# A change to a kernel

A Trainium2 kernel in raw Bass. Each change is traced through the code before it is run; then its result is given, and at the end why.

## The inputs

From the reference program:

~~~python
kernel_name = 'mk_conv_seq_d2_conv_nhwc768_r4_295d19'
~~~

The reference program's inputs, by name, type and shape:

~~~text
x: float32 [1, 48, 48, 192]
L0_conv_qkv_w: float32 [192, 576]
L0_conv_qkv_b: float32 [576]
L0_conv_proj_w: float32 [192, 192]
L0_conv_proj_b: float32 [192]
L0_conv_rel_pos_h: float32 [95, 16]
L0_conv_rel_pos_w: float32 [95, 16]
L0_conv_ln1_g: float32 [192]
L0_conv_ln1_b: float32 [192]
L0_conv_ln2_g: float32 [192]
L0_conv_ln2_b: float32 [192]
L0_conv_mlp_w1: float32 [192, 768]
L0_conv_mlp_b1: float32 [768]
L0_conv_mlp_w2: float32 [768, 192]
L0_conv_mlp_b2: float32 [192]
L1_conv_g1: float32 [192]
L1_conv_be1: float32 [192]
L1_conv_g2: float32 [192]
L1_conv_be2: float32 [192]
L1_conv_w1: float32 [8, 24, 24, 2]
L1_conv_b1: float32 [8, 24, 2]
L1_conv_w2: float32 [8, 24, 24, 2]
L1_conv_b2: float32 [8, 24, 2]
L1_conv_fc1_w: float32 [192, 768]
L1_conv_fc1_b: float32 [768]
L1_conv_fc2_w: float32 [768, 192]
L1_conv_fc2_b: float32 [192]
~~~

## The kernel

This version passes the check below. Parts that the changes do not touch are left out, as marked.

~~~python
from contextlib import ExitStack
import concourse.bass as bass
from concourse import mybir
F32 = mybir.dt.float32
F16 = mybir.dt.float16
ALU = mybir.AluOpType
ACT = mybir.ActivationFunctionType
AX = mybir.AxisListType.X
ds = bass.ds
S = 48
N = S * S
C = 192
C2 = C // 2
NH = 12
HD = C // NH
SCALE = HD ** -0.5
T = 96
NT = N // T
CT = 4
NC = NT // CT
CW = CT * T
HID = 4 * C
HM = HID // 128
KT = N // 128
QW = 2 * CW
# ... lines 26 to 34 left out
OR = 6
# ... lines 36 to 43 left out
KG = 5
# ... lines 45 to 51 left out
EPS = 1e-5
WS = 256.0
# ... lines 54 to 56 left out
def wait_used(eng, sem, count):
    if not (isinstance(count, int) and count <= 0):
        eng.wait_ge(sem, count)
def norm_stats(dve, nc, src, stats, mv, rstd, sem, n):
    dve.nop(nofuse=True)
    for t in range(CT):
        ins = nc.vector.bn_stats(stats[:, t, :], src[:, t, :])
    ins.then_inc(sem["stats"], 1)
    dve.wait_ge(sem["stats"], n + 1)
    dve.nop(nofuse=True)
    for t in range(CT):
        ins = nc.vector.bn_aggr(mv[:, t, :], stats[:, t, :])
    ins.then_inc(sem["mean"], 1)
    dve.wait_ge(sem["mean"], n + 1)
    nc.vector.tensor_scalar(rstd[:, 0, :], mv[:, :, 1], EPS, None, ALU.add).then_inc(sem["var"], 1)
def norm_chunk(dve, nc, src, stats, mv, rstd, dst, sem, n, dst_free, beside_root=lambda: None):
    norm_stats(dve, nc, src, stats, mv, rstd, sem, n)
    beside_root()
    dve.wait_ge(sem["rstd"], n + 1)
    dst_free()
    for t in range(CT):
        ins = nc.vector.tensor_scalar(dst[:, t, :], src[:, t, :], mv[:, t, 0:1], rstd[:, 1, t:t + 1],
                                      ALU.subtract, ALU.mult)
    ins.then_inc(sem["out"], 1)
def norm_root(pool, nc, rstd, sem, n):
    pool.wait_ge(sem["var"], n + 1)
    nc.gpsimd.tensor_tensor(rstd[:, 1, :], rstd[:, 0, :], rstd[:, 2, :], ALU.pow).then_inc(sem["rstd"], 1)
def build(nc, d, out):
    ctx = ExitStack()
    with ctx:
# ... lines 87 to 90 left out
        def norm_sems(name):
            return {k: sem(f"{name}_{k}") for k in ("stats", "mean", "var", "rstd", "out")}
        kq_d = nc.dram_tensor("kq_d", (2, 2, C, N), F16).ap()
        qw_d = nc.dram_tensor("qw_d", (2, C, N), F16).ap()
# ... lines 95 to 99 left out
        with ExitStack() as r:
            khl = sb("khl", [C2, 2, 4, 2, CW], F16, r)
# ... lines 102 to 111 left out
        gain = [sb(f"gain{i}", [C2, 2]) for i in range(3)]
        shift = [sb(f"shift{i}", [C2, 2]) for i in range(3)]
# ... lines 114 to 128 left out
        xh2 = [sb(f"xh{i}", [T, CT, C]) for i in range(2)]
        stats = sb("stats", [T, CT, 6])
        mv = sb("mv", [T, CT, 2])
        rstd = sb("rstd", [T, 3, CT])
        khlw = sb("khlw", [C2, 2, 2, 2, CW], F16)
# ... lines 134 to 138 left out
        with ExitStack() as r:
            rel = [sb(f"rel{i}", [2 * S, S, S], F32, r) for i in range(2)]
            rel_hi = [sb(f"rel_hi{i}", [2 * S, S, S], F16, r) for i in range(2)]
            xnt = [sb(f"xnt{i}", [C2 + 1, 2, CW], F32, r) for i in range(2)]
            xnk = [sb(f"xnk{i}", [C2 + 1, 2, CW], F32, r) for i in range(2)]
# ... lines 144 to 146 left out
        with ExitStack() as r:
            x1 = sb("x1", [T, NT, C], F32, r)
            xnt_all = sb("xnt_all", [C2, NC, 2, 2, CW], F16, r)
            r3 = sb("r3", [T, NT, C], F32, r)
# ... lines 151 to 166 left out
        with ExitStack() as r:
            v_ext = sb("v_ext", [128, 2, KT, 32], F32, r)
            prob = sb("prob", [128, 4, QW], F32, r)
            o_sb = sb("o_sb", [128, 2, CW], F32, r)
            w_up_f = [sb(f"w_up_f{i}", [C2, 2, HID], F32, r) for i in range(2)]
            w_dn_f = [sb(f"w_dn_f{i}", [128, HM, C], F32, r) for i in range(2)]
        with ExitStack() as r:
            hid_f = sb("hid_f", [128, HM, CW], F32, r)
# ... lines 175 to 183 left out
        hid = sb("hid", [128, HM, 2, CW], F16)
# ... lines 185 to 188 left out
        xnt_f = sb("xnt_f", [C2, 2, CW])
        f_in = sb("f_in", [2 * S, 2, KG * C + FPAD])
        at_t = sb("at_t", [C2 + 1, 2, CW])
        ps = ctx.enter_context(nc.psum_tensor("ps", [128, 8, 512], F32))
# ... lines 193 to 260 left out
        ln2 = norm_sems("ln2")
        t2_ps = sem("t2_ps")
        xn2_ok = sem("xn2_ok")
        up0 = {k: sem(f"mlp0_{k}") for k in ("up_ps", "act", "hi", "lo", "dn_ps", "sum")}
        up1 = {k: sem(f"mlp1_{k}") for k in ("up_ps", "act", "hi", "lo", "dn_ps", "sum")}
# ... lines 266 to 287 left out
        iw_ps = sem("iw_ps")
        x3_ok = sem("x3_ok")
# ... lines 290 to 292 left out
        ln4 = norm_sems("ln4")
        t4_ps = sem("t4_ps")
        xn4_ok = sem("xn4_ok")
# ... lines 296 to 300 left out
        def load(eng, dst, src):
            eng.dma_start(dst, src, allow_slow_non_contiguous=True).then_inc(consts, 16)
            NCONST[0] += 16
        def load_weights(eng):
            load(eng, w_proj[C2:C2 + 1, 1, :], d["L0_conv_proj_b"].rearrange("(o c) -> o c", o=1))
            load(eng, w_proj[0:C2, :, :], d["L0_conv_proj_w"].rearrange("(k p) n -> p k n", p=C2))
            for i, bu in enumerate(("L0_conv_mlp_b1", "L1_conv_fc1_b")):
                load(eng, b_up[i][:, :], d[bu].rearrange("(m p) -> p m", p=128))
            load(eng, gain[1][:, :], d["L0_conv_ln2_g"].rearrange("(k p) -> p k", p=C2))
            load(eng, shift[1][:, :], d["L0_conv_ln2_b"].rearrange("(k p) -> p k", p=C2))
            load(eng, gain[2][:, :], d["L1_conv_g2"].rearrange("(k p) -> p k", p=C2))
            load(eng, shift[2][:, :], d["L1_conv_be2"].rearrange("(k p) -> p k", p=C2))
            for i, nm in enumerate(("L0_conv_mlp_b2", "L1_conv_g1", "L1_conv_be1", "L1_conv_fc2_b")):
# ... lines 314 to 356 left out
        def is_at(n, head):
            return isinstance(n, int) and n == head
        def units_of(n):
            return units(is_at(n, 0), is_at(n, NH - 1))
        def flat(n):
            return [u for x in range(2 * STEPS) for u in units_of(n)[x]]
        before = [("max", 0, k) for k in range(GU)] + [("max", 1, k) for k in range(LEAD)]
# ... lines 364 to 367 left out
        def units_before(n):
            return len(before) + (0 if is_at(n, 0) else n * U_HEAD - 1)
# ... lines 370 to 373 left out
        def ring_slot(n, p, u):
            if is_at(n, NH - 1) and flat(n)[u][:2] == ("out", 1):
                return FREE_BANK
            return (len(before) + (0 if is_at(n, 0) else p * U_HEAD - 1) + u) % RING
# ... lines 378 to 382 left out
        POOL_TILES = 4
# ... lines 384 to 386 left out
        OP_ORDER = [(s, i) for tiles in (range(5), range(5, OT)) for s in (0, 2) for i in tiles]
# ... lines 388 to 400 left out
        def _(sp):
# ... lines 402 to 404 left out
            def load_q96(k, c2):
                cols = slice(2 * c2 * CW, 2 * (c2 + 1) * CW)
                for r, part in enumerate((0, 1, 0)):
                    src = (kq_d[1, part], qw_d[part])[k][:, cols].rearrange("(x m) t -> m x t", m=2 * HD)
                    dst = q96[k][2 * HD * r:2 * HD * (r + 1), :, :, cols].rearrange("p g i t -> p (g i) t")
                    sp.dma_start(dst, src).then_inc(qw_in if k else qh_in[c2], 16)
# ... lines 411 to 418 left out
            def first(dst, src):
                sp.dma_start(dst, src, allow_slow_non_contiguous=True).then_inc(first_in, 16)
# ... lines 421 to 428 left out
            first(gain[0][:, :], d["L0_conv_ln1_g"].rearrange("(k p) -> p k", p=C2))
            first(shift[0][:, :], d["L0_conv_ln1_b"].rearrange("(k p) -> p k", p=C2))
# ... lines 431 to 435 left out
            def store_kq(c, which):
                for i in which:
                    dst = kq_d[i // 2, :, (i % 2) * C2:(i % 2 + 1) * C2, c * CW:(c + 1) * CW]
                    sp.dma_start(dst.rearrange("l p t -> p l t"), khl[:, c % 2, i, :, :])\
                      .then_inc((k_out if i < 2 else q_rows_out)[c % 2], 16)
            for c in range(NC):
# ... lines 442 to 454 left out
                for i in range(2):
                    dst = qw_d[:, i * C2:(i + 1) * C2, c * CW:(c + 1) * CW]
# ... lines 457 to 462 left out
            def load_c(n, p, step=None):
                parts = [(qc[p][0:HD, :], kq_d[1, 0:1, ds(n * HD, HD), :]),
                         (kc[p][0:HD, :], kq_d[0, 0:1, ds(n * HD, HD), :])]
                for ab in range(2):
                    parts.append((qc[p][HD + ab * S:HD + (ab + 1) * S, :], rel_d[ab, ds(n, 1), :, 0, :]))
                for i, (dst, src) in enumerate(parts):
                    if step is not None:
                        sp.wait_ge(s_ps, step + i)
                    sp.dma_start(dst, src.rearrange("o p t -> (o p) t")).then_inc(c_in[p], 16)
            def load_k(n, p, step=None):
                for r, part in enumerate((0, 0, 1)):
# ... lines 474 to 478 left out
            def load_qv(n, q, b, step=None):
# ... lines 480 to 485 left out
                for r, part in enumerate((0, 1, 0)):
                    sp.dma_start(qv[r * HD:(r + 1) * HD, b, 0, :],
                                 kq_d[1, part, ds(n * HD, HD), q * QW:(q + 1) * QW]).then_inc(q_rows_in[b], 16)
                parts = []
                for i in range(3):
                    r = 3 * HD
                    parts.append((v3[r:r + 2 * R3, i, :, :], rows(0, i)))
                    r += 2 * R3
                    parts.append((v3[r:r + 2 * R3, :, i, :], rows(1, i)))
                for i, (dst, src) in enumerate(parts):
                    if step is not None:
                        wait_used(sp, s_ps, step + i + 1)
                    sp.dma_start(dst, src).then_inc(qv_in[b], 16)
# ... lines 499 to 505 left out
            def period(n, p):
                last = is_at(n, NH - 1)
                for q in range(1, NQ):
# ... lines 509 to 513 left out
                    if q == 2 and not last and not is_at(n, NH - 2):
                        load_c(n + 2, p, step + M_STEP)
                    if is_at(n, 0):
                        store_rel(3, i0=q - 1, i1=q, done=q_cols)
                    if is_at(n, 1):
                        load_mlp(q - 1, step + M_STEP + 3)
                    if is_at(n, 2) and q == 1:
                        load_weights(sp)
                    if is_at(n, 2) and q == 2:
                        load_transforms(sp)
                    if is_at(n, 3):
                        load_filters(sp, q - 1)
                    if is_at(n, 4) and q == 1:
# ... lines 527 to 531 left out
                if is_at(n, 0):
                    store_rel(3, i0=NQ - 1, done=q_cols)
                    sp.wait_ge(q_cols, LATE_STORES)
            def store_rel(s, cols=slice(0, N), i0=0, i1=H3, done=None):
                first_head = 2 * H3 * (s // 2)
                heads = rel_d[s % 2, first_head + 2 * i0:first_head + 2 * i1]
                for hl in range(2):
                    sp.dma_start(heads[:, :, hl, cols].rearrange("(i e) r t -> (e r) i t", e=2),
                                 stage[STAGE_OF[s]][hl][:, i0:i1, cols]).then_inc(done or q_out[s // 2], 16)
# ... lines 541 to 549 left out
            def load_first_c():
                for dst, src in ((qc, kq_d[1]), (kc, kq_d[0])):
                    sp.dma_start(dst[0][0:HD, :], src[0, 0:HD, :]).then_inc(c_in[0], 16)
# ... lines 553 to 557 left out
            store_rel(0, slice(0, N // 2))
            sp.wait_ge(op_lo, op_done(0, OT - 1))
            sp.dma_start(qc[0][HD:HD + S, :], stage[0][0][0:S, 0, :]).then_inc(c_in[0], 16)
            store_rel(0, slice(N // 2, N))
            sp.wait_ge(op_lo, op_done(1, OT - 1))
            sp.dma_start(qc[0][HD + S:HD + 2 * S, :], stage[2][0][0:S, 0, :]).then_inc(c_in[0], 16)
            store_rel(1, i0=0, i1=1, done=q_first)
# ... lines 565 to 570 left out
            store_rel(1, i0=1, done=q_rest)
            store_rel(2, slice(0, N // 2))
            sp.wait_ge(op_lo, op_done(3, OT - 1))
            sp.wait_ge(m_out, 16)
            store_rel(2, slice(N // 2, N))
# ... lines 576 to 601 left out
            def block0(c, more):
                if more:
                    load_xr(c + 1)
                if not is_at(c, 0):
# ... lines 606 to 622 left out
            f_load(0)
            f_load(1)
            for g in range(G):
                if g + 2 < G:
                    sp.wait_ge(fh_ps, g + 1)
                    f_load(g + 2)
                if g > 0:
                    f_store(g - 1)
# ... lines 631 to 637 stand in the diff
                sp.dma_start(out[c * CW:(c + 1) * CW, :].rearrange("(j p) c -> p j c", p=128), y_o[:, :, :])\
# ... lines 639 to 645 stand in the diff
                  .then_inc(x3t_in[c % 2], 16)
            def block1(c, more):
                if c + 2 < NC:
                    load_u2(c + 2)
                if not is_at(c, 0):
                    store_out(c - 1)
                if more:
                    to_wide_tiles(c + 1)
# ... lines 654 to 660 left out
        def _(pool):
            nc.gpsimd.memset(rstd[:, 2, :], -0.5).then_inc(exponent, 1)
# ... lines 663 to 676 left out
            norm_root(pool, nc, rstd, ln1, 0)
            norm_root(pool, nc, rstd, ln1, 1)
# ... lines 679 to 683 left out
            pool.wait_ge(ln1["rstd"], 2)
# ... lines 685 to 687 left out
            nc.gpsimd.tensor_scalar(half_of[:, 0:1], mask[:, 0:1], -1.0, 1.0, ALU.mult, ALU.add).then_inc(halves, 1)
            for c in range(NC):
                if c + 2 < NC:
                    norm_root(pool, nc, rstd, ln1, c + 2)
# ... lines 692 to 711 left out
            def split_weights(k):
                m, i, down = k // 4, k // 2 % 2, k % 2
                f, pair = (w_dn_f[i], w_dn[i]) if down else (w_up_f[i], w_up[i])
                hi, lo = (pair[:, 0, :, :], pair[:, 1, :, :]) if down else (pair[:, :, 0, :], pair[:, :, 1, :])
                if m == 0:
                    pool.wait_ge(w_mlp_in, 64)
                    nc.gpsimd.tensor_scalar(f[:, :, :], f[:, :, :], WS, None, ALU.mult).then_inc(w_scaled, 1)
# ... lines 719 to 722 left out
                else:
                    nc.gpsimd.tensor_tensor(lo, f[:, :, :], hi, ALU.subtract).then_inc(w_pair, 1)
# ... lines 725 to 745 left out
            def lo_of_hidden(c, sems, tiles=range(HM)):
                for m in tiles:
                    pool.wait_ge(sems["hi"], c * HM + m + 1)
                    nc.gpsimd.tensor_tensor(hid[:, m, 1, :], hid_f[:, m, :], hid[:, m, 0, :],
                                            ALU.subtract).then_inc(sems["lo"], 1)
            def bias_into(c, row, norm, done):
                pool.wait_ge(norm["out"], c + 1)
                x1_c = x1[:, ds(c * CT, CT), :]
                nc.gpsimd.tensor_tensor(x1_c, x1_c, rows[0:T, row:row + 1, :].to_broadcast([T, CT, C]),
                                        ALU.add).then_inc(done, 1)
            def block0(c, more):
                lo_of_hidden(c, up0, range(POOL_TILES))
                if more:
                    norm_root(pool, nc, rstd, ln2, c + 1)
                    bias_into(c + 1, 0, ln2, x1b_ok)
                if not is_at(c, 0):
                    if not more:
                        pool.wait_ge(up0["lo"], NC * HM)
                    skip(c - 1)
                if more:
                    norm_root(pool, nc, rstd, ln3, c)
                else:
                    for a in range(2):
                        pool.wait_ge(ln3["var"], NC + a)
                        nc.gpsimd.tensor_tensor(rstd[:, 1, a:CT:2], rstd[:, 0, a:CT:2], rstd[:, 2, a:CT:2],
                                                ALU.pow).then_inc(ln3["rstd"], 1)
            def skip(c):
                pool.wait_ge(h1_ok, c + 1 if c + 1 < NC else NC + 1)
                nc.gpsimd.tensor_tensor(r3[:, ds(c * CT, CT), :], h1[:, :, :], y_sb[:, :, :],
                                        ALU.add).then_inc(r3_ok, 1)
            norm_root(pool, nc, rstd, ln2, 0)
            bias_into(0, 0, ln2, x1b_ok)
            chunks(block0)
            skip(NC - 1)
            for b in range(2):
                nc.gpsimd.memset(f_in[:, b, KG * C:KG * C + FPAD], 0.0)
            nc.gpsimd.tensor_copy(f_b2[:, :, :, :], f_b2s[:, :].rearrange("p (g c) -> p g c", g=FG).unsqueeze(2)
                                  .to_broadcast([FP, FG, KG, FC])).then_inc(f_b2_ok, 1)
            nc.gpsimd.memset(f_a[:, 2 * FN:2 * FN + FPAD], 0.0).then_inc(f_pads, 1)
            def bias_into_wide(c):
                pool.wait_ge(x3t_in[c % 2], 16 * (c // 2 + 1))
                x = x3t[:, c % 2, :, :]
# ... lines 788 to 797 stand in the diff
            act.wait_ge(exponent, 1)
            nc.scalar.activation(table_in[:, :], rstd[:, 2, :], ACT.Copy)
            act.wait_ge(first_in, FIRST)
            nc.scalar.activation(w_qkv[0:C2, :, C:2 * C], w_qkv[0:C2, :, C:2 * C], ACT.Copy, scale=SCALE)
            nc.scalar.activation(w_qkv[C2:C2 + 1, 1, C:2 * C], w_qkv[C2:C2 + 1, 1, C:2 * C], ACT.Copy,
                                 scale=SCALE).then_inc(wk_ok, 1)
            def in_key_order(x):
                return x.rearrange("p (j a b) -> p a j b", j=3, b=R3)
            def gain_bias(c):
                act.wait_ge(t1_ps, c + 1)
                wait_used(act, v_ps, c - 1)
                for k in range(2):
                    ins = nc.scalar.activation(xnt[c % 2][0:C2, k, :], ps[0:C2, k, 0:CW], ACT.Identity,
                                               bias=shift[0][:, k:k + 1], scale=gain[0][:, k:k + 1])
                ins.then_inc(xnt_ok, 1)
                for k in range(2):
                    ins = nc.scalar.activation(in_key_order(xnk[c % 2][0:C2, k, :]),
                                               ps[0:C2, k, 0:CW].rearrange("p (a j b) -> p a j b", j=3, b=R3),
                                               ACT.Identity, bias=shift[0][:, k:k + 1],
                                               scale=gain[0][:, k:k + 1])
# ... lines 818 to 822 left out
            def table(i, e):
                act.wait_ge(rel_pair, i + 1)
                act.wait_ge(halves, 2)
                nc.scalar.activation(stat[i][:, :, e * S:(e + 1) * S], rel_hi[i][:, :, :], ACT.Copy,
                                     scale=half_of[:, e:e + 1]).then_inc(stat_done, 1)
            def high_parts(c, which):
                for j in which:
                    act.wait_ge(kq_ps, 4 * c + j + 1)
                    nc.scalar.activation(khl[:, c % 2, KQ_ORDER[j], 0, :], ps[0:C2, 2 + KQ_ORDER[j], 0:CW],
# ... lines 832 to 846 left out
            for tile, (s, i) in enumerate(OP_ORDER):
# ... lines 848 to 851 left out
            act.dma_start(m_d[0].rearrange("(k t) -> k t", t=128), mneg[:, :]).then_inc(m_out, 16)
            act.wait_ge(m_out, 16)
            act.dma_start(qv[QR:QR + 1, 0, :, :],
                          m_d[0:1, :].unsqueeze(1).to_broadcast([1, NV, QW])).then_inc(qv_in[0], 16)
            act.wait_ge(q_first, 32)
            act.wait_ge(q_rest, 32)
            def attn_transposed(c, bank=4):
                act.wait_ge(at_ps, c + 1)
# ... lines 860 to 872 stand in the diff
                    act.wait_ge(s_ps, n * STEPS + s + 1)
                    if not (is_at(n, 0) and s < 4):
                        act.wait_ge(pv_ps, n * PAIRS + (s - 4) // 2 + 1)
                    nc.scalar.activation(prob[:, s4(p, s), :].rearrange("p (a b) -> p a b", a=2),
                                         ps[:, 3 + 2 * (s % 2):5 + 2 * (s % 2), 0:CW],
                                         ACT.Exp).then_inc(p_ok, 1)
                    if s == 1 and not is_at(n, 0):
                        out_group(n - 1, 1 - p, NQ - 1)
                    elif s % GS == 1 and s > 1:
                        out_group(n, p, s // GS - 1)
                    if is_at(n, NH - 1):
                        if s == AT_SLOT // 2 + 1:
                            attn_transposed(0, 0)
                        if s == NORM_SLOT // 2 + 1:
                            norm_transposed(0, 0, t2_ps, xn2_ok, 0)
            def out_group(n, p, q):
# ... lines 889 to 892 left out
                elif q == 1 and not is_at(n, 0):
                    act.wait_ge(unit_ps, units_to(n, "out", -1))
                elif q == 0 and not is_at(n, 0):
                    act.wait_ge(unit_ps, units_to(n - 1, "out", 1))
                nc.scalar.activation(o_sb[:, par, :], ps[:, 7, 0:CW], ACT.Copy).then_inc(o_ok, 1)
# ... lines 898 to 903 left out
            for layer in range(2):
                ins = nc.scalar.activation(f_w[FR:FP, layer, :, 0, 0:FC], f_w[FR:FP, layer, :, 0, 0:FC], ACT.Copy,
                                           scale=-1.0)
# ... lines 907 to 910 left out
            def gelus(c, i, sems, between):
                wait_used(act, sems["lo"], c * HM)
                def hi(m):
                    act.wait_ge(sems["act"], c * HM + m + 1)
                    nc.scalar.activation(hid[:, m, 0, :], hid_f[:, m, :], ACT.Copy).then_inc(sems["hi"], 1)
                for m in range(HM):
# ... lines 917 to 919 left out
                    nc.scalar.activation(hid_f[:, m, :], ps[:, m % 2, 0:CW], ACT.Gelu,
                                         bias=b_up[i][:, m:m + 1], scale=1 / WS).then_inc(sems["act"], 1)
# ... lines 922 to 931 left out
            def block0(c, more):
                gelus(c, 0, up0, lambda: attn_transposed(c + 1) if more else None)
                if more:
                    norm_transposed(c + 1, 0, t2_ps, xn2_ok)
# ... lines 936 to 958 left out
            for g in range(G):
                act.wait_ge(f1_ps, g + 1)
                wait_used(act, f2_ps, g)
                for j in range(FG):
                    w = KG * S
                    ins = nc.scalar.activation(f_a[:, j * w:(j + 1) * w],
                                               ps[0:FP, 2 + j // 2, j % 2 * w:(j % 2 + 1) * w],
                                               ACT.Relu, bias=f_b1[:, j:j + 1])
# ... lines 967 to 972 left out
            def block1(c, more):
                gelus(c, 1, up1, lambda: None)
                if more:
                    norm_transposed(c + 1, 1, t4_ps, xn4_ok)
            norm_transposed(0, 1, t4_ps, xn4_ok)
            chunks(block1)
        @block.tensor
        def _(pe):
            def mm(o, l, r, start=True, stop=True):
                return nc.tensor.matmul(o, l, r, start=start, stop=stop)
            def mm_quarters(bank, w, l, r):
                for c in range(0, 128, 32):
                    ins = nc.tensor.matmul(ps[c:c + 32, bank, 0:w], l[:, c:c + 32], r, start=True, stop=True,
                                           tile_position=(0, c))
                return ins
# ... lines 988 to 996 stand in the diff
            pe.wait_ge(first_in, FIRST)
            def transpose_chunk(c):
                pe.wait_ge(ln1["out"], c + 1)
                wait_used(pe, xnk_ok, c)
                transposes(xh2[c % 2], 0).then_inc(t1_ps, 1)
            def warm_up(count):
                for _ in range(count):
                    mm(ps[:, 7, 0:128], ident[:, :], ident[:, :])
# ... lines 1005 to 1009 left out
            for c in range(NC):
# ... lines 1011 to 1013 left out
                for j, i in enumerate(KQ_ORDER):
# ... lines 1015 to 1021 left out
                    mm(ps[0:C2, 2 + i, 0:CW], w_qkv[0:C2, 0, col:col + C2], xn[0:C2, 0, :], stop=False)
                    mm(ps[0:C2, 2 + i, 0:CW], w_qkv[:, 1, col:col + C2], xn[:, 1, :],
# ... lines 1024 to 1034 left out
            def op_tile(s, i):
# ... lines 1036 to 1038 left out
                for j in range(OR):
                    r, bank = OR * i + j, ps[0:2 * S, 2 * (tile % 4) + j // 3, 0:9 * S]
                    if s % 2 == 0:
                        x = q96[0][:, g, :, r * S:(r + 1) * S]
                        o = bank.rearrange("p (n y) -> p n y", n=H3)[:, :, (j % 3) * S:(j % 3 + 1) * S]
                    else:
                        x = q96[1][:, g, :, :].rearrange("p i (b w h) -> p (i b) w h", b=NC, w=S)[:, :, r, :]
                        o = bank.rearrange("p (y x z) -> p y x z", y=3, z=8)[:, j % 3, :, :]
# ... lines 1047 to 1056 left out
            def ring_unit(n, p, unit, count, slot):
# ... lines 1058 to 1060 left out
                if kind == "max" and is_at(n, 0) and group == NQ and k == 0:
# ... lines 1062 to 1064 left out
                if not (isinstance(count, int) and count < RING):
                    ends = is_at(n, NH - 1) and kind == "out" and group > 0
# ... lines 1067 to 1085 left out
            def attn_transposed(c, bank=4):
                if c > 1:
                    pe.wait_ge(unit_ok, U_ALL)
                wait_used(pe, xn2_ok, 2 * c)
                transposes(attn[:, c * CT:(c + 1) * CT, :], bank).then_inc(at_ps, 1)
            def project(c, bank=6):
                pe.wait_ge(att_ok, c + 1)
                for t in range(CT):
                    for k in range(2):
                        ins = mm(ps[0:T, bank + t // 2, (t % 2) * C:(t % 2 + 1) * C],
# ... lines 1096 to 1103 stand in the diff
            pe.wait_ge(v_one, 1)
            pe.wait_ge(onehot_k_in[0], 80)
            pe.wait_ge(sel_in, 16)
            def scores(n, p, s, j):
                k0, q = (s % GS) * 128, s // GS
                if j == 0 and (s >= 2 or not is_at(n, 0)):
                    pe.wait_ge(p_ok, n * STEPS + s - 1)
                v = (2 - s % GS // 6) * 3 + 2 - s % 3
# ... lines 1112 to 1114 left out
                ins = mm_quarters(3 + 2 * (s % 2) + j, CW, ka[0:QR + 1, p, k0:k0 + 128],
                                  qv[0:QR + 1, (p + q) % 2, v, j * CW:(j + 1) * CW])
                if j == 1:
                    ins.then_inc(s_ps, 1)
            def values(n, p, s):
                q = s // GS
                pe.wait_ge(p_ok, n * STEPS + s + 2)
                if s % GS == 0 and not (is_at(n, 0) and q == 0):
                    pe.wait_ge(o_ok, n * NQ + q)
                for e in range(2):
                    for j in range(2):
                        r = 32 * (2 * e + j)
                        ins = nc.tensor.matmul(ps[r:r + 32, 7, 0:CW], v_ext[:, p, (s + e) % GS, :],
                                               prob[:, s4(p, s + e), j * CW:(j + 1) * CW],
# ... lines 1129 to 1131 left out
            def period(n, p):
                at, u = units_of(n), 0
                if is_at(n, 1):
                    pe.wait_ge(onehot_k_in[1], 80)
                pe.wait_ge(k_in[p], 48 * ((n // 2) + 1))
                def slot_units(x):
                    nonlocal u
                    if is_at(n, NH - 1):
                        if x == AT_SLOT:
                            pe.wait_ge(unit_ok, units_before(n) + u)
                            attn_transposed(0, 0)
                        if x == PROJECT_SLOT:
                            pe.wait_ge(at_one, 1)
# ... lines 1145 to 1151 stand in the diff
                for s in range(0, STEPS, 2):
                    scores(n, p, s, 0)
                    scores(n, p, s, 1)
                    slot_units(2 * s)
                    scores(n, p, s + 1, 0)
                    slot_units(2 * s + 1)
                    scores(n, p, s + 1, 1)
                    slot_units(2 * s + 2)
                    if s == 0 and not is_at(n, 0):
# ... lines 1161 to 1175 left out
            def up(c, i, sems, before_tile):
                x = chunk_of(xnt_all, c)
                def hi_products(m):
                    wait_used(pe, sems["act"], c * HM + m - 1 if m > 1 or not is_at(c, 0) else 0)
                    for k in range(2):
                        for part in range(2):
                            mm(ps[:, m % 2, 0:CW], w_up[i][:, k, part, m * 128:(m + 1) * 128], x[:, k, 0, :],
                               start=(k == 0 and part == 0), stop=False)
                def lo_products(m):
                    for k in range(2):
                        ins = mm(ps[:, m % 2, 0:CW], w_up[i][:, k, 0, m * 128:(m + 1) * 128], x[:, k, 1, :],
# ... lines 1187 to 1199 left out
            def down(c, i, sems, half_way):
                W, late = (T, (1, 3)) if i == 0 else (128, (1,))
                def hi_products(t, tiles):
                    for m in tiles:
                        for part in range(2):
                            mm(down_tile(t), hid[:, m, 0, t * W:(t + 1) * W], w_dn[i][:, part, m, :],
                               start=(m == 0 and part == 0), stop=False)
                def lo_products(t):
                    for m in range(HM):
                        ins = mm(down_tile(t), hid[:, m, 1, t * W:(t + 1) * W], w_dn[i][:, 0, m, :],
                                 start=False, stop=(m == HM - 1))
                    return ins
                apart = i == 0 and c == NC - 1
                def down_tile(t):
                    return ps[0:W, (4 if apart and t in late else 2) + t // 2, (t % 2) * C:(t % 2 + 1) * C]
                wait_used(pe, sems["sum"], c)
                for tiles in (range(HM - 2), range(HM - 2, HM - 1), range(HM - 1, HM)):
                    pe.wait_ge(sems["hi"], c * HM + tiles.stop)
                    for t in (0, 2):
                        hi_products(t, tiles)
                if i == 1:
                    half_way()
                pe.wait_ge(sems["lo"], (c + 1) * HM)
                for t in (0, 2):
                    ins = lo_products(t)
                if apart:
                    ins.then_inc(sems["dn_ps"], 1)
                if i == 0:
                    half_way()
                for t in late:
                    hi_products(t, range(HM))
                    ins = lo_products(t)
                ins.then_inc(sems["dn_ps"], 1)
# ... lines 1233 to 1238 left out
            def block0(c, more):
                def project_next():
                    if is_at(c, 0):
# ... lines 1242 to 1244 left out
                up(c, 0, up0, {2: lambda: attn_transposed(c + 1), 4: project_next} if more else {})
                if is_at(c, 0):
                    pe.wait_ge(unit_ok, U_ALL)
                down(c, 0, up0, lambda: norm_transposed(c + 1, ln2, t2_ps) if more else None)
                if c > 0:
                    if more:
# ... lines 1251 to 1257 left out
            for a in range(2):
# ... lines 1259 to 1261 left out
                stay_awake((12, 44)[a], 0, hid[:, 0, 0, :])
# ... lines 1263 to 1275 left out
            def layer1(g):
                pe.wait_ge(fx_ok, g + 1)
                wait_used(pe, fa_ok, g)
                for j in range(FG):
                    cols = slice(j % 2 * KG * S, (j % 2 + 1) * KG * S)
                    ins = mm(ps[0:FP, 2 + j // 2, cols],
                             f_w[:, 0, j, :, :].rearrange("p r c -> p (r c)")[:, 0:FP], f_x[:, j // 2, cols])
# ... lines 1283 to 1298 left out
            def inverse(g):
                pe.wait_ge(fo_ok, g + 1)
                wait_used(pe, fu_ok, g)
                for a in range(2):
                    if g == G - 1:
                        pe.wait_ge(fo_ok, G + a)
                    ins = mm(ps[0:2 * S, 6 + a, 0:FN], dft_hi[:, :], f_o[:, a, :])
                    if g == G - 1 and a == 0:
                        ins.then_inc(fi_ps, 1)
                ins.then_inc(fi_ps, 1)
# ... lines 1309 to 1313 left out
            for g in range(G):
                layer1(g)
                if g + 1 < G:
                    transform(g + 1)
                if g > 0:
                    inverse(g - 1)
                layer2(g)
            stay_awake(4, 3, hid[:, 0, 0, :])
            inverse(G - 1)
# ... lines 1323 to 1342 stand in the diff
        def _(dve):
            def norm1(c):
                dve.wait_ge(x_in[c % 2], 16 * (c // 2 + 1))
                norm_chunk(dve, nc, xin2[c % 2], stats, mv, rstd, xh2[c % 2], ln1, c,
                           lambda: wait_used(dve, t1_ps, c - 1))
            norm1(0)
            norm1(1)
            def table_parts(i):
                dve.wait_ge(rel_h16, i + 1)
                dve.wait_ge(halves, 1)
                nc.vector.scalar_tensor_tensor(out=rel_hi[i][:, :, :], in0=rel_hi[i][:, :, :],
                                               scalar=mask[:, 2:3], in1=rel[i][:, :, :],
                                               op0=ALU.mult, op1=ALU.add).then_inc(rel_pair, 1)
            for c in range(NC):
# ... lines 1357 to 1360 left out
                for j, i in enumerate(KQ_ORDER):
                    dve.wait_ge(kq_hi, 4 * c + j + 1)
                    lo, hi, x = khl[:, c % 2, i, 1, :], khl[:, c % 2, i, 0, :], ps[0:C2, 2 + i, 0:CW]
                    nc.vector.tensor_tensor(lo, x, hi, ALU.subtract).then_inc(kq_lo, 1)
# ... lines 1365 to 1370 left out
            for tile, (s, i) in enumerate(OP_ORDER):
                dve.wait_ge(op_hi, tile + 1)
                (out_hi, out_lo), x = operand_tiles(s, i)
                nc.vector.tensor_tensor(out_lo, x, out_hi, ALU.subtract).then_inc(op_lo, 1)
# ... lines 1375 to 1377 left out
            def lo_of_input(c, i):
                dve.wait_ge(x_hi, i * NC + c + 1)
                x = chunk_of(xnt_all, c)
                nc.vector.tensor_tensor(x[:, :, 1, :], xnt_f[:, :, :], x[:, :, 0, :], ALU.subtract).then_inc(x_lo, 1)
            def projected(c, bank=6, beside_root=lambda: None):
                dve.wait_ge(pr_ps, c + 1)
                dve.wait_ge(xr_in, 16 * (c + 1))
                x1_c = x1[:, ds(c * CT, CT), :]
                nc.vector.tensor_tensor(x1_c.rearrange("p (a b) c -> p a (b c)", a=2), ps[0:T, bank:bank + 2, 0:2 * C],
                                        xin[:, :, :].rearrange("p (a b) c -> p a (b c)", a=2),
                                        ALU.add).then_inc(x1_ok, 1)
                dve.wait_ge(x1_ok, c + 1)
                norm_chunk(dve, nc, x1_c, stats, mv, rstd, xh2[0], ln2, c,
                           lambda: wait_used(dve, t2_ps, c), beside_root)
            def ring_unit(n, p, unit, count, slot):
# ... lines 1393 to 1395 left out
                if kind == "max":
                    if k == 0:
                        wait_used(dve, mx_red, 0 if is_at(n, 0) and group < NQ else n * NQ + group - 2)
# ... lines 1399 to 1404 left out
                elif kind == "mt":
                    if not (is_at(n, 0) and group == 0):
                        dve.wait_ge(m_out, 16 * (n * NQ + group))
                    nc.vector.tensor_scalar(mneg[:, :], ps[0:GT, slot, 0:128], -1.0, None,
                                            ALU.mult).then_inc(unit_ok, 1)
                else:
# ... lines 1411 to 1417 left out
                    nc.vector.tensor_tensor(a.rearrange("p (h t) c -> p h t c", h=2), o[:, :, :, 0:HD],
                                            r.unsqueeze(3).to_broadcast([T, 2, CT, HD]),
                                            ALU.mult).then_inc(unit_ok, 1)
            def period(n, p):
                for u, unit in enumerate(flat(n)):
                    if is_at(n, NH - 1) and unit[:2] == ("out", 1):
                        projected(0, 0)
                    ring_unit(n, p, unit, units_before(n) + u, ring_slot(n, p, u))
            for u, unit in enumerate(before):
# ... lines 1427 to 1437 left out
            def mlp_sum(c, sems, res_ok, free):
# ... lines 1439 to 1441 left out
                nc.vector.scalar_tensor_tensor(out=y_sb[:, :, :].rearrange("p (a b) c -> p a (b c)", a=2),
                                               in0=ps[0:T, 2:4, 0:2 * C], scalar=1 / WS,
                                               in1=x1[:, ds(c * CT, CT), :].rearrange("p (a b) c -> p a (b c)", a=2),
                                               op0=ALU.mult, op1=ALU.add).then_inc(sems["sum"], 1)
            def lo_of_hidden(c, sems, tiles):
                for m in tiles:
                    dve.wait_ge(sems["hi"], c * HM + m + 1)
                    nc.vector.tensor_tensor(hid[:, m, 1, :], hid_f[:, m, :], hid[:, m, 0, :],
                                            ALU.subtract).then_inc(sems["lo"], 1)
            def last_norm():
                x1_c = x1[:, (NC - 1) * CT:NC * CT, :]
                dve.wait_ge(x1b_ok, NC)
                dve.wait_ge(r3_ok, NC - 1)
                for a in range(2):
                    dve.wait_ge(up0["dn_ps"], NC + a)
                    nc.vector.scalar_tensor_tensor(out=y_sb[:, a:CT:2, :], in0=ps[0:T, 2 + 2 * a:4 + 2 * a, a * C:(a + 1) * C],
                                                   scalar=1 / WS, in1=x1_c[:, a:CT:2, :],
                                                   op0=ALU.mult, op1=ALU.add).then_inc(up0["sum"], 1)
                    dve.wait_ge(up0["sum"], NC + a)
                    dve.nop(nofuse=True)
                    for t in (a, a + 2):
                        ins = nc.vector.bn_stats(stats[:, t, :], y_sb[:, t, :])
                    ins.then_inc(ln3["stats"], 1)
                    dve.wait_ge(ln3["stats"], NC + a)
                    dve.nop(nofuse=True)
                    for t in (a, a + 2):
                        ins = nc.vector.bn_aggr(mv[:, t, :], stats[:, t, :])
                    ins.then_inc(ln3["mean"], 1)
                    dve.wait_ge(ln3["mean"], NC + a)
                    nc.vector.tensor_scalar(rstd[:, 0, a:CT:2], mv[:, a:CT:2, 1], EPS, None,
                                            ALU.add).then_inc(ln3["var"], 1)
                    for t in (a, a + 2):
                        ins = nc.vector.scalar_tensor_tensor(out=xh2[1][:, t, :], in0=y_sb[:, t, :],
                                                             scalar=mv[:, t, 0:1], in1=rows[0:T, 1, :],
                                                             op0=ALU.subtract, op1=ALU.mult)
                    ins.then_inc(h1_mul, 1)
                    dve.wait_ge(h1_mul, NC + a)
                    dve.wait_ge(ln3["rstd"], NC + a)
                    dve.wait_ge(fw_ps, NC - 1)
                    for t in (a, a + 2):
                        ins = nc.vector.scalar_tensor_tensor(out=h1[:, t, :], in0=xh2[1][:, t, :],
                                                             scalar=rstd[:, 1, t:t + 1], in1=rows[0:T, 2, :],
                                                             op0=ALU.mult, op1=ALU.add)
                    ins.then_inc(h1_ok, 1)
            def block0(c, more):
                tiles = range(POOL_TILES, HM)
                if more:
                    projected(c + 1, 6, lambda: lo_of_hidden(c, up0, tiles))
                    lo_of_input(c + 1, 0)
                else:
                    lo_of_hidden(c, up0, tiles)
# ... lines 1493 to 1496 left out
                norm_stats(dve, nc, y_sb, stats, mv, rstd, ln3, c)
                for t in range(CT):
                    ins = nc.vector.scalar_tensor_tensor(out=xh2[1][:, t, :], in0=y_sb[:, t, :], scalar=mv[:, t, 0:1],
                                                         in1=rows[0:T, 1, :], op0=ALU.subtract, op1=ALU.mult)
                ins.then_inc(h1_mul, 1)
                dve.wait_ge(h1_mul, c + 1)
                dve.wait_ge(ln3["rstd"], c + 1)
                wait_used(dve, fw_ps, c)
                wait_used(dve, r3_ok, c)
                for t in range(CT):
                    ins = nc.vector.scalar_tensor_tensor(out=h1[:, t, :], in0=xh2[1][:, t, :],
                                                         scalar=rstd[:, 1, t:t + 1], in1=rows[0:T, 2, :],
                                                         op0=ALU.mult, op1=ALU.add)
                ins.then_inc(h1_ok, 1)
            chunks(block0)
            def shrink(count, g, h):
                dve.wait_ge(f2_ps, count)
                dve.wait_ge(f_b2_ok, 1)
                nc.vector.tensor_tensor(f_y[:, h, :], ps[0:FP, 4:6, 0:FN][:, h, :],
                                        f_b2[:, :, :, :].rearrange("p (a g) f c -> p a (g f c)", a=2)[:, h, :],
                                        ALU.add).then_inc(fy_ok, 1)
                dve.wait_ge(fy_ok, count)
                nc.vector.tensor_scalar(f_c[:, h, :], f_y[:, h, :], -LAM, LAM, ALU.max, ALU.min).then_inc(fc_ok, 1)
                dve.wait_ge(fc_ok, count)
                wait_used(dve, fi_ps, g)
                nc.vector.tensor_tensor(f_o[:, h, :], f_y[:, h, :], f_c[:, h, :], ALU.subtract).then_inc(fo_ok, 1)
            for g in range(G - 1):
                shrink(g + 1, g, slice(0, 2))
# ... lines 1525 to 1539 stand in the diff
                else:
                    lo_of_hidden(c, up1, range(2))
                lo_of_hidden(c, up1, range(2, HM))
                if more:
                    lo_of_input(c + 1, 1)
                dve.wait_ge(up1["dn_ps"], c + 1)
                dve.wait_ge(x3b_ok, c + 1)
                wait_used(dve, y_out, 16 * c)
                x3 = x3t[:, c % 2, :, :].rearrange("p t c -> p (t c)")
                y = y_o[:, :, :].rearrange("p t c -> p (t c)")
                nc.vector.scalar_tensor_tensor(out=y[:, 0:2 * C], in0=ps[:, 2, 0:2 * C], scalar=1 / WS,
                                               in1=x3[:, 0:2 * C], op0=ALU.mult, op1=ALU.add)
# ... lines 1552 to 1558 stand in the diff
_FLAT = ("L0_conv_qkv_w", "L0_conv_proj_w", "L0_conv_proj_b", "L0_conv_ln1_g", "L0_conv_ln1_b", "L0_conv_ln2_g",
         "L0_conv_ln2_b", "L0_conv_mlp_w1", "L0_conv_mlp_b1", "L0_conv_mlp_w2", "L0_conv_mlp_b2", "L1_conv_g1",
         "L1_conv_be1", "L1_conv_g2", "L1_conv_be2", "L1_conv_fc1_w", "L1_conv_fc1_b", "L1_conv_fc2_w",
         "L1_conv_fc2_b")
def constants():
    import numpy as np
    r = np.arange(S)
    c = {"c_ident": np.eye(128, dtype=np.float32)}
    mask = np.zeros((128, 3), np.float32)
# ... lines 1568 to 1630 left out
~~~

## The check

Each version is built for the chip and then run in the instruction-level simulator with its race detector on. The run must end, and the outputs must be finite and agree with the reference within bounds. A version can fail by a data race, a semaphore race, a deadlock, NaN or inf, wrong values, a read of memory that it has not written, or a refusal by the build. The simulator fills memory that was never written with NaN and refuses most reads of bytes that still belong to an earlier tile. The race detector takes semaphore waits and drains, with what follows from them, as order. Queue order serves between TensorE's matmuls and transposes, except in the row-tile case below; on another engine it does not order a compute instruction's write after an earlier compute instruction's read, whatever the distance. It also counts as data races, when nothing orders them, two engines on one PSUM bank and 32-partition quadrant, reads included; two matmuls from different row tiles of one tiling mode into one bank and quadrant; and two Pool instructions in which different Q7 cores both read or both write the same 16 partitions, the cores being counted from each operand's start partition. A wait on an engine's compute instruction covers its earlier compute instructions. Most reads of SBUF or PSUM bytes last written under another tensor's name are refused, padding included.

## Change 1, to the kernel above

~~~diff
--- before.py
+++ after.py
@@ -631,7 +631,7 @@
             f_store(G - 1)
             sp.wait_ge(fu_out, 32 * G)
             def load_u2(c):
-                wait_used(sp, iw_ps, c)
+                wait_used(sp, iw_ps, c + 1 if c > 0 else 0)
                 sp.dma_start(u_sb[:, :, :], u2_t[:, ds(c * CT, CT), :]).then_inc(u2_in, 16)
             def store_out(c):
                 sp.wait_ge(up1["sum"], c + 1)
@@ -639,7 +639,7 @@
                   .then_inc(y_out, 16)
             def to_wide_tiles(c):
                 rows_c = x3_d[c * CW:(c + 1) * CW, :]
-                sp.wait_ge(x3_ok, c + 1)
+                sp.wait_ge(x3_ok, c + 2)
                 sp.dma_start(rows_c.rearrange("(t p) c -> p t c", p=T), x1[:, ds(c * CT, CT), :]).then_inc(x3_out, 16)
                 sp.wait_ge(x3_out, 16 * (c + 1))
                 sp.dma_start(x3t[:, c % 2, :, :], rows_c.rearrange("(j p) c -> p j c", p=128))\
@@ -788,10 +788,13 @@
                 nc.gpsimd.tensor_tensor(x, x, rows[:, 3:4, :].to_broadcast([128, 3, C]), ALU.add).then_inc(x3b_ok, 1)
             def block1(c, more):
                 if more:
-                    norm_root(pool, nc, rstd, ln4, c + 1)
+                    norm_root(pool, nc, rstd, ln4, c + 2)
                 pool.wait_ge(up1["lo"], (c + 1) * HM)
                 bias_into_wide(c)
-            norm_root(pool, nc, rstd, ln4, 0)
+            for a in range(2):
+                pool.wait_ge(ln4["var"], a + 1)
+                nc.gpsimd.tensor_tensor(rstd[:, 1, 2 * a:2 * a + 2], rstd[:, 0, 2 * a:2 * a + 2],
+                                        rstd[:, 2, 2 * a:2 * a + 2], ALU.pow).then_inc(ln4["rstd"], 1)
             chunks(block1)
         @block.scalar
         def _(act):
@@ -860,13 +863,15 @@
                 wait_used(act, pr_ps, c)
                 nc.scalar.activation(at_t[0:C2, :, :], ps[0:C2, bank:bank + 2, 0:CW], ACT.Copy).then_inc(att_ok, 1)
             def norm_transposed(c, i, ps_sem, done, bank=4):
-                act.wait_ge(ps_sem, c + 1)
                 wait_used(act, x_lo, c + i * NC)
-                for k in range(2):
-                    nc.scalar.activation(xnt_f[:, k, :], ps[0:C2, bank + k, 0:CW], ACT.Identity,
-                                         bias=shift[1 + i][:, k:k + 1], scale=gain[1 + i][:, k:k + 1])\
-                      .then_inc(done, 1)
-                act.wait_ge(done, 2 * c + 2)
+                parts = [slice(0, CW // 2), slice(CW // 2, CW)] if i == 1 and is_at(c, 0) else [slice(0, CW)]
+                for a, cols in enumerate(parts):
+                    act.wait_ge(ps_sem, c + i + a + (0 if i == 1 and is_at(c, 0) else 1))
+                    for k in range(2):
+                        nc.scalar.activation(xnt_f[:, k, cols], ps[0:C2, bank + k, cols], ACT.Identity,
+                                             bias=shift[1 + i][:, k:k + 1], scale=gain[1 + i][:, k:k + 1])\
+                          .then_inc(done, 1)
+                act.wait_ge(done, 2 * (c + i) + 2)
                 nc.scalar.activation(chunk_of(xnt_all, c)[:, :, 0, :], xnt_f[:, :, :], ACT.Copy).then_inc(x_hi, 1)
             def period(n, p):
                 for s in range(STEPS):
@@ -988,9 +993,9 @@
             def stay_awake(count, bank, x):
                 for _ in range(count):
                     mm(ps[:, bank, 0:CW], x[:, 0:128], x[:, 0:CW])
-            def transposes(src, bank):
+            def transposes(src, bank, tiles=range(CT)):
                 for k in range(2):
-                    for t in range(CT):
+                    for t in tiles:
                         ins = nc.tensor.transpose(ps[0:C2, bank + k, t * T:(t + 1) * T],
                                                   src[:, t, k * C2:(k + 1) * C2], ident[0:T, 0:T])
                 return ins
@@ -1096,8 +1101,8 @@
                                  at_t[0:C2 + k, k, t * T:(t + 1) * T], w_proj[0:C2 + k, k, :],
                                  start=(k == 0), stop=(k == 1))
                 ins.then_inc(pr_ps, 1)
-            def norm_transposed(c, norm, done, bank=4):
-                pe.wait_ge(norm["out"], c + 1)
+            def norm_transposed(c, norm, done, halved=0, bank=4):
+                pe.wait_ge(norm["out"], c + 1 + halved)
                 transposes(xh2[0], bank).then_inc(done, 1)
             for u, unit in enumerate(before):
                 ring_unit(0, 0, unit, u, u % RING)
@@ -1145,7 +1150,7 @@
                             project(0, 0)
                         if x == NORM_SLOT:
                             pe.wait_ge(x1_ok, 1)
-                            norm_transposed(0, ln2, t2_ps, 0)
+                            norm_transposed(0, ln2, t2_ps, bank=0)
                     for unit in at[x]:
                         ring_unit(n, p, unit, units_before(n) + u, ring_slot(n, p, u))
                         u += 1
@@ -1323,20 +1328,23 @@
             stay_awake(42, 3, hid[:, 0, 0, :])
             def inverse_w(c):
                 pe.wait_ge(u2_in, 16 * (c + 1))
-                wait_used(pe, x3_ok, c)
+                wait_used(pe, x3_ok, c + 1 if c > 0 else 0)
                 for j in range(2):
                     ins = mm(ps[0:T, 6 + j, 0:2 * C], idft_w[:, :],
                              u_sb[:, 2 * j:2 * j + 2, :].rearrange("p t c -> p (t c)"))
-                ins.then_inc(iw_ps, 1)
+                    if c == 0 or j == 1:
+                        ins.then_inc(iw_ps, 1)
             def block1(c, more):
                 if more:
                     inverse_w(c + 1)
                 up(c, 1, up1, {})
-                down(c, 1, up1, lambda: norm_transposed(c + 1, ln4, t4_ps) if more else None)
+                down(c, 1, up1, lambda: norm_transposed(c + 1, ln4, t4_ps, 1) if more else None)
             pe.wait_ge(fu_ok, G)
             inverse_w(0)
-            stay_awake(30, 3, hid[:, 0, 0, :])
-            norm_transposed(0, ln4, t4_ps)
+            stay_awake(16, 3, hid[:, 0, 0, :])
+            for a in range(2):
+                pe.wait_ge(ln4["out"], a + 1)
+                transposes(xh2[0], 4, range(2 * a, 2 * a + 2)).then_inc(t4_ps, 1)
             stay_awake(8, 3, hid[:, 0, 0, :])
             chunks(block1)
         @block.vector
@@ -1525,15 +1533,40 @@
             for a in range(2):
                 shrink(G + a, G - 1, slice(a, a + 1))
             dve.wait_ge(r3_ok, NC)
+            def first_inverse():
+                x3_c, r3_c = x1[:, 0:CT, :], r3[:, 0:CT, :]
+                for a in range(2):
+                    tiles = slice(2 * a, 2 * a + 2)
+                    dve.wait_ge(iw_ps, a + 1)
+                    nc.vector.tensor_tensor(x3_c[:, tiles, :], ps[0:T, 6 + a, 0:2 * C].rearrange("p (t c) -> p t c", t=2),
+                                            r3_c[:, tiles, :], ALU.add).then_inc(x3_ok, 1)
+                    dve.wait_ge(x3_ok, a + 1)
+                    dve.nop(nofuse=True)
+                    for t in (2 * a, 2 * a + 1):
+                        ins = nc.vector.bn_stats(stats[:, t, :], x3_c[:, t, :])
+                    ins.then_inc(ln4["stats"], 1)
+                    dve.wait_ge(ln4["stats"], a + 1)
+                    dve.nop(nofuse=True)
+                    for t in (2 * a, 2 * a + 1):
+                        ins = nc.vector.bn_aggr(mv[:, t, :], stats[:, t, :])
+                    ins.then_inc(ln4["mean"], 1)
+                    dve.wait_ge(ln4["mean"], a + 1)
+                    nc.vector.tensor_scalar(rstd[:, 0, tiles], mv[:, tiles, 1], EPS, None, ALU.add).then_inc(ln4["var"], 1)
+                for a in range(2):
+                    dve.wait_ge(ln4["rstd"], a + 1)
+                    for t in (2 * a, 2 * a + 1):
+                        ins = nc.vector.tensor_scalar(xh2[0][:, t, :], x3_c[:, t, :], mv[:, t, 0:1], rstd[:, 1, t:t + 1],
+                                                      ALU.subtract, ALU.mult)
+                    ins.then_inc(ln4["out"], 1)
             def inverse(c, beside_root):
-                dve.wait_ge(iw_ps, c + 1)
+                dve.wait_ge(iw_ps, c + 2)
                 x3_c = x1[:, ds(c * CT, CT), :]
                 nc.vector.tensor_tensor(x3_c.rearrange("p (a b) c -> p a (b c)", a=2), ps[0:T, 6:8, 0:2 * C],
                                         r3[:, ds(c * CT, CT), :].rearrange("p (a b) c -> p a (b c)", a=2),
                                         ALU.add).then_inc(x3_ok, 1)
-                dve.wait_ge(x3_ok, c + 1)
-                norm_chunk(dve, nc, x3_c, stats, mv, rstd, xh2[0], ln4, c,
-                           lambda: wait_used(dve, t4_ps, c), beside_root)
+                dve.wait_ge(x3_ok, c + 2)
+                norm_chunk(dve, nc, x3_c, stats, mv, rstd, xh2[0], ln4, c + 1,
+                           lambda: wait_used(dve, t4_ps, c + 1), beside_root)
             def block1(c, more):
                 if more:
                     inverse(c + 1, lambda: lo_of_hidden(c, up1, range(2)))
@@ -1552,7 +1585,7 @@
                 nc.vector.scalar_tensor_tensor(out=y[:, 2 * C:3 * C], in0=ps[:, 3, 0:C], scalar=1 / WS,
                                                in1=x3[:, 2 * C:3 * C], op0=ALU.mult, op1=ALU.add)\
                   .then_inc(up1["sum"], 1)
-            inverse(0, lambda: None)
+            first_inverse()
             lo_of_input(0, 1)
             chunks(block1)
         assert NCONST[0] == ALL_CONSTS, (NCONST[0], ALL_CONSTS)
~~~

### Trace

1. The diff, in order.
   - SP `load_u2`: the `iw_ps` threshold becomes c + 1 for c > 0. SP `to_wide_tiles`: `x3_ok` becomes c + 2.
   - Pool: `norm_root(..., ln4, c + 2)`. The first root is split into two `pow` instructions on columns 0:2 and 2:4 of `rstd`.
   - ACT `norm_transposed`: for i = 1, c = 0 it reads banks 4 and 5 in two column halves, and the `done` and `ps_sem` counts shift by i.
   - PE: `transposes` gains `tiles`, and `norm_transposed` gains `halved` before `bank`. The head 11 call uses `bank=0`.
   - PE: `inverse_w` increments twice for c = 0 and its `x3_ok` wait shifts. `stay_awake` drops from 30 to 16. The first ln4 transposes are split over `ln4["out"]` 1 and 2, with `t4_ps` incremented for each.
   - DVE: new `first_inverse` (banks 6 and 7, `x1`, `r3`, `stats`, `mv`, `rstd`, `xh2[0]`). `inverse` counts shift by one.

2. `iw_ps`. `if c == 0 or j == 1:` gives 2 after chunk 0, 3 after chunk 1, 4 after chunk 2 and 7 after chunk 5. `load_u2(c)` must see chunk c - 1 done. For c = 1 it waits for 2, for c = 3 it waits for 4, for c = 5 it waits for 6, and each equals the count after chunk c - 1. DVE `inverse(1)` waits for 3 and `inverse(5)` for 7. Both are reachable and exact.

3. `x3_ok`. `first_inverse` gives 1 and 2, then `inverse(1)` gives 3 and `inverse(5)` gives 7. `to_wide_tiles(0)` waits for 2, so both halves of `x1[:, 0:4, :]` are written. `to_wide_tiles(5)` waits for 7. PE `inverse_w(1)` waits for 2 before overwriting banks 6 and 7, and both were read by the two adds. `inverse_w(5)` waits for 6, the count of `inverse(4)`. Closed.

4. Does the first add collide with PE? At a = 0 DVE reads `ps[0:T, 6, 0:384]` while PE may write bank 7 (j = 1). The Trainium skill's PSUM page puts collisions at bank × quadrant, and these are different banks. The shapes are [96, 2, 192] for all three operands, with one PSUM input. `stay_awake` writes bank 3. No conflict.

5. ln4 on DVE and Pool. `stats`, `mean` and `var` each reach 2 in `first_inverse`, and each stage's read follows a wait: `dve.wait_ge(x3_ok, a + 1)`, `stats` a + 1, `mean` a + 1. Pool waits for `var` a + 1, then writes `rstd[:, 1, 2a:2a+2]`. Meanwhile DVE may write `rstd[:, 0, 2:4]`, which are disjoint bytes from those Pool reads at a = 0. Both Pool instructions start at partition 0, so the same cores serve the same partitions. DVE waits for `rstd` 1 and 2 before the scaling.
   For chunk 1, `norm_chunk` takes n = 2 and waits for 3 everywhere. Pool in `block1(0)` runs `norm_root(..., 2)`, waiting for `var` 3. In the last round with `more`, c = 4, n = 6 and `var` reaches 7. Closed.

6. Is `mv` overwritten by `inverse(1)` before the scaling reads of `first_inverse` finish? `lo_of_input(0, 1)` waits for `x_hi` NC + 1. That comes after ACT's wait on `t4_ps` 2, which follows PE's wait on `ln4["out"]` 2. The last scaling is covered.

7. `xh2[0]`. `inverse(c)` waits for `t4_ps` c + 1. The count after chunk 0 is 2 and `inverse(1)` waits for 2. After chunk 1 it is 3 and `inverse(2)` waits for 3. PE `norm_transposed(1, ln4, t4_ps, 1)` waits for `out` 3, which `norm_chunk` with n = 2 raises. Closed.

8. ACT counts. For i = 0 the wait is c + 1 and `done` is 2c + 2, as before. For i = 1, c = 0 the waits are `ps_sem` 1 then 2, and four increments of `xn4_ok` meet 2(0 + 1) + 2 = 4. For c = 1, `ps_sem` is 3 and `done` is 6. For c = 5 they are 7 and 14. All reachable, so no hang arises here. `CW // 2` = 192 = 2T, so the halves match tiles 0–1 and 2–3.

9. `halved` was placed before `bank`. The head 11 call now reads `norm_transposed(0, ln2, t2_ps, bank=0)`, so bank 0 is kept. The other calls take bank 4 by default.

10. Banks 4 and 5 in the split. PE issues:
    `pe.wait_ge(ln4["out"], 1)`; `transposes(xh2[0], 4, range(0, 2))`, `t4_ps` → 1; `pe.wait_ge(ln4["out"], 2)`; `transposes(xh2[0], 4, range(2, 4))`, `t4_ps` → 2.
    The second call writes `ps[0:96, 4, 192:384]` and `ps[0:96, 5, 192:384]`. ACT, after `act.wait_ge(ps_sem, 1)`, reads `ps[0:96, 4, 0:192]` and then `ps[0:96, 5, 0:192]`.
    Does anything hold the second transposes until those reads end? PE's only wait between the two calls is `ln4["out"]` 2. DVE raises that after `dve.wait_ge(ln4["rstd"], 2)`, which Pool raises after `ln4["var"]` 2, from DVE. No link in this chain waits on `xn4_ok` or any ACT instruction that follows `t4_ps` 1. In the other direction ACT's first-half reads wait only for `t4_ps` 1, not 2. The two are therefore unordered.

11. Do the disjoint columns save it? The PSUM page states that a different address in the same bank × quadrant still collides, reads against writes included. Partitions 0:96 cover quadrants 0, 1 and 2 on both sides, and banks 4 and 5 are the same. The detector named in the check counts two engines on one bank and quadrant. The conflict stands for k = 0 (bank 4) and for k = 1 (bank 5). By contrast, `last_norm` reads banks 2 and 3 for a = 0 while `down_tile` places the late tiles in banks 4 and 5, so that split is kept apart by bank.

12. Remaining places. Chunks c > 0 use one whole read after one whole set of transposes. The next transposes come in `down(c)`, after `up(c)`. The operand waits of `up` are in the left-out lines and the diff does not touch them. Operand types are fp32 and legal in all new instructions, and no new buffer is allocated, so the build has nothing new to refuse.

13. Weighing. The counts all balance, so a hang or a semaphore race is not expected, and the values would match wherever the accesses did not coincide. The one fault is the unordered pair in banks 4 and 5: PE's second-half transposes against ACT's first-half `Identity` reads. The missing order is there on every schedule. The forecast is a data race reported as a PSUM bank conflict.

Verdict before the run: it fails with a data race (chance of passing: 4 in 100).

### Result

The version failed with a data race.

~~~text
PsumBankConflict: PSUM bank conflict (core 0): PE WRITE(ps) and the earlier Activation READ(ps) both use PSUM bank 4, partitions 0-31, and nothing orders them: the earlier instruction is Activation instruction #916 and engine PE is only synchronized with Activation instructions through #915.
Prior Instruction I-4118 : ACT Activation wait:S[t4_ps]>=1 out=[dt.float32@xnt_f_set:[[768, 96], [1, 192]]] in=[dt.float32@ps_set+2048:[[4096, 96], [1, 192]], dt.float32@shift2_set:[[2, 96], [1, 1]], dt.float32@gain2_set:[[2, 96], [1, 1]], 0] func=ActivationFunctionType.Identity  update:S[xn4_ok]++1
Current Instruction I-19871 :  PE Matmult wait:S[ln4_out]>=2 out=[dt.float32@ps_set+2240:[[4096, 96], [1, 96]]] in=[dt.float32@ident_set:[[128, 96], [1, 96]], dt.float32@xh0_set+384:[[768, 96], [1, 96]]] start_tensor_calc=True stop_tensor_calc=True is_transpose=True tile_size=(128, 128) tile_position=(0, 0) 
~~~

## Trying a fix

Steps 10 and 11 found this. I-19871 is the second-half transpose, held only by `ln4_out` 2; Activation #916, I-4118, reads bank 4 after `t4_ps` 1. PE's order reaches only #915. PE must wait for both first-half reads, `xn4_ok` 2, which also covers bank 5.

~~~diff
--- before.py
+++ after.py
@@ -1345,4 +1345,5 @@
             for a in range(2):
                 pe.wait_ge(ln4["out"], a + 1)
+                wait_used(pe, xn4_ok, 2 * a)
                 transposes(xh2[0], 4, range(2 * a, 2 * a + 2)).then_inc(t4_ps, 1)
             stay_awake(8, 3, hid[:, 0, 0, :])
~~~

For a = 0 nothing is waited for. For a = 1, `xn4_ok` 2 needs only `t4_ps` 1, already raised, so no cycle forms, and both reads precede the new writes. Increments 3 and 4 follow `t4_ps` 2, hence the new wait, so the semaphore does not race. The remaining risk is a second fault in left-out lines that count `x3_ok`, `iw_ps` or `xn4_ok`; the printed counts balance. Chance of passing: 88 in 100.

The patched version passed the check.

The run confirms in the simulator that ordering PE behind `xn4_ok` 2 clears the conflict, with no second fault; the patched version was not run on a chip. It cures the fault and keeps the split. It gives up the overlap of PE's second transposes with ACT's first-half reads; separate banks, as in `down_tile`, are another place to mend. "`xn4_ok` 2 needs only `t4_ps` 1" is false: ACT first waits for `x_lo` NC, from `lo_of_input` in `block0`. DVE issues that before `first_inverse`, so still no cycle forms.

## Why change 1 failed

The deciding rule is two engines on one bank × 32-partition quadrant, stated by the check and by the Trainium skill's PSUM page. Before the change, ACT read only after all the chunk's transposes had raised one count.

On a chip an actual overlap in time would raise `PSUM_COLLISION` and can corrupt the read, even at disjoint columns, by the same page. The timing on a chip is not run.

The trace in hindsight. The forecast was right. Step 10 decided it: it quoted both PE waits and found no path back from ACT's reads. Step 11 closed the escape through disjoint columns. The bank 5 pair follows by the same lines, but the message does not name it. The patched version leaves the counts of steps 2 to 8 unchanged and adds only a wait on one of them, so in the simulator its pass settles that they balance. Step 12 rested on the left-out operand waits of `up`.

To carry over. When a PSUM hand-over is split so that one engine may read the first half while another writes the second, check that the halves lie in different banks or quadrants, or that a wait orders the two accesses; disjoint columns are not enough.
